# A change to a kernel

A Trainium2 kernel in raw Bass. Each change is traced through the code before it is run; then its result is given, and at the end why.

## The inputs

From the reference program:

~~~python
kernel_name = 'mk_adaln_d1_jaxref_r8_563a82'
_drawn_inputs = setup_inputs
def setup_inputs(seed: int=0):
    np.random.seed(seed)
    _w = jnp.asarray
    def _L0_attn_setup():
        import jax, jax.numpy as jnp
        import numpy as np
        D_HEAD = 64
        MASK_FILL = -1000000.0
        key = jax.random.key(seed)
        ks = jax.random.split(key, 5)
        batch, seq, d_model, n_heads, d_head = (4, 256, 128, 16, D_HEAD)
        bound_qkv = float(np.sqrt(6.0 / (d_model + n_heads * d_head)))
        bound_out = float(np.sqrt(6.0 / (d_head + n_heads * d_model)))
        return {'resid': jax.random.normal(ks[0], (batch, seq, d_model), dtype=jnp.float32), 'W_Q': jax.random.uniform(ks[1], (d_model, n_heads, d_head), jnp.float32, -bound_qkv, bound_qkv), 'W_K': jax.random.uniform(ks[2], (d_model, n_heads, d_head), jnp.float32, -bound_qkv, bound_qkv), 'W_V': jax.random.uniform(ks[3], (d_model, n_heads, d_head), jnp.float32, -bound_qkv, bound_qkv), 'W_out': jax.random.uniform(ks[4], (d_head, n_heads, d_model), jnp.float32, -bound_out, bound_out), 'b_out': jnp.zeros((d_model,), dtype=jnp.float32)}
    _L0_attn_in = _L0_attn_setup()
    def _L0_ffn_setup():
        import jax, jax.numpy as jnp
        import numpy as np
        from jax import lax
        D = 128
        H = 512
        E = 8
        TOPK = 2
        key = jax.random.key(seed)
        ks = jax.random.split(key, 7)
        s = 0.02
        return {'x': jax.random.normal(ks[0], (2, 256, D), dtype=jnp.float32), 'W1': jax.random.normal(ks[1], (E, D, H), dtype=jnp.float32) * s, 'b1': jnp.zeros((E, H), dtype=jnp.float32), 'W2': jax.random.normal(ks[2], (E, H, D), dtype=jnp.float32) * s, 'b2': jnp.zeros((E, D), dtype=jnp.float32), 'Wr': jax.random.normal(ks[3], (D, E), dtype=jnp.float32) * s, 'br': jnp.zeros((E,), dtype=jnp.float32)}
    _L0_ffn_in = _L0_ffn_setup()
    _L0_c = _w((lambda *s: np.random.randn(*s).astype(np.float32) * 0.05)(16, 128))
    _L0_wmod = _w((lambda *s: np.random.randn(*s).astype(np.float32) * 0.05)(128, 6 * 128) * 128 ** (-0.5))
    _d = {'L0_attn_resid': _L0_attn_in['resid'], 'L0_attn_W_Q': _L0_attn_in['W_Q'], 'L0_attn_W_K': _L0_attn_in['W_K'], 'L0_attn_W_V': _L0_attn_in['W_V'], 'L0_attn_W_out': _L0_attn_in['W_out'], 'L0_attn_b_out': _L0_attn_in['b_out'], 'L0_ffn_W1': _L0_ffn_in['W1'], 'L0_ffn_b1': _L0_ffn_in['b1'], 'L0_ffn_W2': _L0_ffn_in['W2'], 'L0_ffn_b2': _L0_ffn_in['b2'], 'L0_ffn_Wr': _L0_ffn_in['Wr'], 'L0_ffn_br': _L0_ffn_in['br'], 'L0_c': _L0_c, 'L0_wmod': _L0_wmod}
    _x0 = _d['L0_attn_resid']
    _d['L0_attn_resid'] = jax.random.normal(jax.random.fold_in(jax.random.key(seed), 1), (16, 512, 128), dtype=_x0.dtype)
    del _x0
    return _d
def setup_inputs(seed=0):
    import zlib
    import numpy as np
    out = dict(_drawn_inputs(seed))
    spreads = {'L0_attn_b_out': (0.0, 0.338),
     'L0_ffn_b1': (0.0, 0.8),
     'L0_ffn_b2': (0.0, 0.487),
     'L0_ffn_br': (0.0, 0.46)}
    factors = {'L0_attn_W_Q': 8.0,
     'L0_attn_W_K': 8.0,
     'L0_attn_W_V': 4.134,
     'L0_attn_W_out': 4.081,
     'L0_ffn_W1': 5.97,
     'L0_ffn_W2': 5.39,
     'L0_ffn_Wr': 3.655}
    for name, (base, spread) in spreads.items():
        noise = np.random.default_rng([zlib.crc32(name.encode()), seed]).standard_normal(out[name].shape)
        drawn = base * np.exp(spread * noise) if base else spread * noise
        out[name] = jnp.asarray(drawn.astype(out[name].dtype))
    for name, factor in factors.items():
        out[name] = (out[name] * factor).astype(out[name].dtype)
    return out
~~~

## The kernel

This version passes the check below. Parts that the changes do not touch are left out, as marked.

~~~python
from contextlib import ExitStack
import concourse.bass as bass
from concourse import mybir
F32 = mybir.dt.float32
F32R = mybir.dt.float32r
ALU = mybir.AluOpType
ACT = mybir.ActivationFunctionType
AX = mybir.AxisListType
ds = bass.ds
P = 128
EPS = 1e-5
NEG = -1e30
BIG = 3e38
GATE_MIN = 0.25
ROW_ORDER = [3, 2, 0, 1]
UNITS = [[3], [2, 0], [1]]
ROW_AT = {3: 0, 2: 512, 0: 896, 1: 1024}
# ... lines 18 to 24 stand in the diff
KEY_AT = {0: 0, 1: 512, 3: 896, 2: 1024}
def masked_at(h, u):
    return (2 + h, 4 + 2 * h, h)[u]
def adaln_moe_kernel(nc, resid, W_Q, W_K, W_V, W_out, b_out, W1, b1, W2, b2, Wr, br, c_in, wmod, out):
    B, S, D = resid.shape
    NH, DH = W_Q.shape[1], W_Q.shape[2]
    E, _, H = W1.shape
    NT = S // P
    NP = NH // 2
    HC = H // P
    QK = NH * DH
    SCALE = float(DH) ** -0.5
    assert D == P and S == 512 and DH == 64 and NP == 8 and E == 8 and HC == 4 and B >= 3
    with ExitStack() as ctx:
        def sb(name, shape, dt=F32, at=ctx):
            return at.enter_context(nc.sbuf_tensor(name, shape, dt))
        def sem(name):
            return ctx.enter_context(nc.semaphore(name))
        banks = ctx.enter_context(nc.psum_tensor("banks", [P, 8, 512], F32))
        q_bank, k_bank = banks[:, 0, :], banks[:, 1, :]
        s_banks = [banks[:, 2 + i, :] for i in range(4)]
        z_bank, g_bank = banks[:, 6, :], banks[:, 7, :]
        T_BANK = [g_bank, s_banks[0], z_bank, g_bank, s_banks[1]]
        S_BANK = [s_banks[0:2], s_banks[2:4], [z_bank, g_bank]]
        x_all = sb("x_all", [P, B * NT, D])
        ident = sb("ident", [P, P])
        mod_cols = sb("mod_cols", [P, 6, B])
        gate_cols = sb("gate_cols", [P, 2, B])
# ... lines 53 to 55 left out
        b2_cols = sb("b2_cols", [P, E])
# ... lines 57 to 64 left out
        def pair(per, b, p):
            return per * NP * b + per * p
# ... lines 67 to 83 left out
        with ExitStack() as pa:
# ... lines 85 to 100 left out
            v_sb = sa("v_sb", [P, NT, QK])
            probs = sa("probs", [P, 2, 2, HEAD_COLS])
        with ExitStack() as pb:
# ... lines 104 to 110 left out
            hidden = sbb("hidden", [P, 2, HC, S])
            hid_lo = sbb("hid_lo", [P, 2, HC, S], F32R)
            hid_hi = sbb("hid_hi", [P, 2, HC, S], F32R)
            w_rows = sbb("w_rows", [P, E, S])
            y_w = sbb("y_w", [P, S])
            acc = sbb("acc", [P, S])
# ... lines 117 to 120 left out
            bo_col = sa("bo_col", [P, 1])
            neg_max = sa("neg_max", [P, 2, 8])
# ... lines 123 to 129 stand in the diff
            b1_rows = zv[0:E * HC, 1152:1152 + P]
            b2_rows = zv[0:E, 1600:1600 + D]
            c_cols = zv[:, 1280:1280 + B]
            e_c = zv[:, 1312:1312 + B]
# ... lines 134 to 141 stand in the diff
            logits = sa("logits", [P, NT, E])
            top = sa("top", [P, NT, E])
# ... lines 144 to 152 left out
            acc_gated = sa("acc_gated", [P, S])
            y_result = sa("y_result", [P, NT, D])
            y_banks = [banks[:, 4, :], banks[:, 5, :]]
            hT_bank, wT_bank, out_bank = banks[:, 6, :], banks[:, 6, :], banks[:, 6, :]
# ... lines 157 to 163 left out
            def raw_of(layer, e):
                return w_raw[:, e, :]
            def expert(b, e):
                return E * b + e
# ... lines 168 to 175 stand in the diff
            r_T_ps, r_full, r_hi, r_lo = (sem(f"r_{n}") for n in ("T_ps", "full", "hi", "lo"))
# ... lines 177 to 179 left out
            w_laid = [sem(f"w_laid_{e}") for e in range(E)]
            r_chain = sem("r_chain")
            hid_ps, hid, hid_hi_act, hid_hi_dve, hid_lo_ok = (
                sem(n) for n in ("hid_ps", "hid", "hid_hi_act", "hid_hi_dve", "hid_lo_ok"))
# ... lines 184 to 189 stand in the diff
            load_mod = sem("load_mod")
# ... lines 191 to 199 left out
            mod_ps = sem("mod_ps")
# ... lines 201 to 206 stand in the diff
            z_ps = sem("z_ps")
# ... lines 208 to 215 left out
            v_done = sem("v_done")
# ... lines 217 to 222 left out
            t_dve = sem("t_dve")
            s_masked = sem("s_masked")
# ... lines 225 to 235 left out
            with nc.Block() as block:
                @block.sync
                def _(sp):
# ... lines 239 to 258 left out
                    def lay_weights(b, first):
# ... lines 260 to 262 left out
                        sp.wait_ge(w_written, 16 * (b + 1))
                        for e in range(E):
                            if not first:
                                sp.wait_ge(y_weighted, expert(b - 1, e) + 1)
                            sp.dma_start(w_rows[:, e, :], w_kept[ds(b, 1), e, :].rearrange("b s -> (b s)").partition_broadcast(P))\
                                .then_inc(w_laid[e], 16)
                    def store(b):
                        sp.wait_ge(y_out, b + 1)
                        sp.dma_start(out[ds(b, 1)].rearrange("b (t p) d -> p (b t) d", p=P), y_result[:, :, :])\
                            .then_inc(stored, 16)
# ... lines 273 to 277 left out
                    def experts(b, first, last):
                        if not first:
                            store(b - 1)
# ... lines 281 to 288 stand in the diff
                        wait_alone(pool, ln_mv, NT * b + NT)
                        pool.tensor_scalar(var_eps[:, :], meanvar[:, :, 1], EPS, 1.0, ALU.add, ALU.mult)\
# ... lines 291 to 293 left out
                    pool.memset(ident[:, :], 0.0).then_inc(pool_zero, 1)
# ... lines 295 to 319 left out
                    def add_expert(b, e):
                        wait_alone(pool, y_weighted, expert(b, e) + 1)
                        if e > 1:
                            wait_alone(pool, y_summed, summed(b, e - 1))
                        pool.tensor_tensor(acc[:, :], acc[:, :], y_w[:, :], ALU.add).then_inc(y_summed, 1)
                    def split_expert(layer, e):
                        hi, lo = w_parts(layer, e)
                        wait_rounded(pool, layer, e)
                        pool.tensor_tensor(lo, raw_of(layer, e), hi.bitcast(F32), ALU.subtract).then_inc(w_split_pool, 1)
# ... lines 329 to 343 left out
                    for e in range(HC, E):
                        split_expert(1, e)
                    def experts(b, first, last):
                        if not first:
                            add_expert(b - 1, E - 1)
# ... lines 349 to 361 stand in the diff
                        pe.matmul(ps, a[0], b[0], start=True, stop=False)
# ... lines 363 to 365 left out
                    def project_q(b, p):
# ... lines 367 to 369 left out
                        cols = slice(p * P, (p + 1) * P)
                        split_product(q_bank, (wq[0][:, cols], wq[1][:, cols]), h_cols).then_inc(qk_ps, 1)
                    def project_k(b, p):
                        if not isinstance(b, int) or b > 0 or p > 0:
                            pe.wait_ge(k_lo, pair(1, b, p))
                        cols = slice(p * P, (p + 1) * P)
                        split_product(k_bank, (wk[0][:, cols], wk[1][:, cols]), h_cols).then_inc(qk_ps, 1)
                    def h_transposes(b):
                        pe.wait_ge(ln_xn, NT * b + NT)
                        for t in range(NT):
                            mm = pe.transpose(s_banks[3][:, t * P:(t + 1) * P], xn[:, t, :], ident[:, :])
                        mm.then_inc(lnT_ps, 1)
# ... lines 382 to 436 left out
                    def values(b, p, n, i):
                        t, half = i % 4, (i // 4) % 2
                        if i == 8:
                            pe.wait_ge(h_rest, b + 2)
                        pe.wait_ge(s_masked, pair(8, b, p) + 8)
                        toks, cols = slice(t * P, (t + 1) * P), slice(half * 512, half * 512 + 512)
                        split_product(s_banks[2 + n], (h_hi[:, toks], h_lo[:, toks]),
                                      (wv[0][:, cols], wv[1][:, cols])).then_inc(v_ps, 1)
# ... lines 445 to 465 left out
                    def router_logits(b, bank=logit_bank):
                        pe.wait_ge(r_full, b + 1)
                        for t in range(NT):
                            mm = pe.matmul(bank[:, t * E:(t + 1) * E], hf[:, t * P:(t + 1) * P],
                                           wr_sb[:, :], start=True, stop=True)
                        mm.then_inc(r_logit_ps, 1)
                    def weights_T(b, bank=wT_bank):
                        pe.wait_ge(r_w, b + 1)
                        pe.transpose(bank[0:NT * E, 0:P], w_now[:, :, :].rearrange("p t e -> p (t e)"), ident[:, :])\
                            .then_inc(r_wT_ps, 1)
                    def first_chunk(b, e, c, begin):
                        if not begin:
                            pe.wait_ge(hid, HC * expert(b, e - 1) + c + 1)
                        cols = slice(c * P, (c + 1) * P)
                        pe.matmul(banks[:, c, :], w1_hi[:, e, cols], h_hi[:, :], start=True, stop=False)
                        pe.matmul(banks[:, c, :], w1_lo[:, e, cols], h_hi[:, :], start=False, stop=False)
                        pe.matmul(banks[:, c, :], w1_hi[:, e, cols], h_lo[:, :], start=False, stop=True)\
                            .then_inc(hid_ps, 1)
# ... lines 484 to 499 left out
                    def sum_T(b):
                        pe.wait_ge(y_gated, b + 1)
                        for t in range(NT):
                            mm = pe.transpose(out_bank[:, t * P:(t + 1) * P], acc_gated[:, t * P:(t + 1) * P],
                                              ident[:, :])
                        mm.then_inc(out_ps, 1)
                    def body(b, first, last):
                        if not first:
                            values(b - 1, NP - 1, 0, 8)
                        for p in range(NP):
                            begin, young = first and p == 0, first and p < 2
                            has_next = not (last and p == NP - 1)
                            prev, prev2, nxt = before(b, p), two_before(b, p), after(b, p)
# ... lines 513 to 517 left out
                            if ready:
                                pe.wait_ge(v_done, 8 * b + ready[-1] + 1)
                            now = chunks(p, first, last)
# ... lines 521 to 528 left out
                            if p == 7:
                                pe.wait_ge(o_half, b + 1)
# ... lines 531 to 548 stand in the diff
                                pe.wait_ge(s_masked, pair(8, b, p) + 8)
                                h_transposes(b + 1)
# ... lines 551 to 582 stand in the diff
                    pe.transpose(g_bank[:, 64:64 + E], b2_rows, ident[0:E, 0:E]).then_inc(b_ps, 1)
                    end = B - 1
                    batches(pe, body)
                    weigh_values(end, NP - 2)
# ... lines 587 to 590 left out
                    first_chunk(0, 0, 0, True)
                    first_chunk(0, 0, 1, True)
# ... lines 593 to 603 stand in the diff
                    project_out(end, 1, pair(8, end, NP))
                    first_chunk(0, 1, 2, False)
                    first_chunk(0, 1, 3, False)
                    attention_T(end, None)
                    def experts(b, first, last):
                        for e in range(E):
# ... lines 610 to 625 left out
                            if not last and e == 3:
                                if not first:
                                    pe.wait_ge(y_out, b)
# ... lines 629 to 631 left out
                            if not last and e == 6:
                                weights_T(b + 1)
                            if first and e == E - 1:
# ... lines 635 to 641 stand in the diff
                        act.wait_ge(lnT_ps, b + 1)
                        if not isinstance(b, int) or b > 0:
                            act.wait_ge(h_rest, b)
                        act.activation(hf[:, :], s_banks[3], ACT.Identity, bias=mod_cols[:, 0, ds(b, 1)],
                                       scale=mod_cols[:, 1, ds(b, 1)]).then_inc(h_full, 1)
                    def round_q(b, p, reused):
                        act.wait_ge(qk_ps, pair(2, b, p) + 1)
                        if reused:
                            act.wait_ge(s_ps, pair(3, b, p) - 3)
                        act.activation(q_hi2[:, p % 2, :], q_bank, ACT.Copy).then_inc(q_hi, 1)
                    def round_k(b, p):
                        act.wait_ge(qk_ps, pair(2, b, p) + 2)
                        act.activation(k_hi2[:, p % 2, :], k_bank, ACT.Copy).then_inc(k_hi, 1)
                    def evac_T(b, p, u, begin):
# ... lines 656 to 658 left out
                        act.activation(probs_T[:, u // 2, 512:1024], T_BANK[u], ACT.Copy).then_inc(t_act, 1)
# ... lines 660 to 668 left out
                    def round_h(b):
# ... lines 670 to 672 left out
                        act.activation(h_hi[:, :], hf[:, :], ACT.Copy).then_inc(h_rounded, 1)
                    def round_z(b, p):
                        act.wait_ge(z_ps, pair(1, b, p) + 1)
                        act.activation(z_hi[:, p, :], z_bank, ACT.Copy).then_inc(z_rounded, 1)
                    def half_out(b):
# ... lines 678 to 680 left out
                        act.activation(o_part[:, :], s_banks[3], ACT.Identity, bias=bo_gated[:, ds(b, 1)],
                                       scale=gate_cols[:, 0, ds(b, 1)]).then_inc(o_half, 1)
                    def values_out(b, n, i):
                        cols = slice((i // 4) % 2 * 512, (i // 4) % 2 * 512 + 512)
                        act.wait_ge(v_ps, 8 * b + i + 1)
# ... lines 686 to 699 stand in the diff
                    round_weights(2)
                    def router_h_evac(b, bank=hT_bank):
# ... lines 702 to 706 left out
                        act.activation(hf[:, :], bank, ACT.Identity, bias=mod_cols[:, 3, ds(b, 1)],
                                       scale=mod_cols[:, 4, ds(b, 1)]).then_inc(r_full, 1)
# ... lines 709 to 711 left out
                    def router_round_h(b):
                        act.wait_ge(r_full, b + 1)
                        if not isinstance(b, int) or b > 0:
                            act.wait_ge(hid_ps, HC * expert(b, 0))
                        else:
                            act.wait_ge(qk_ps, 2 * NP * B)
                        act.activation(h_hi[:, :], hf[:, :], ACT.Copy).then_inc(r_hi, 1)
# ... lines 719 to 723 left out
                    def gate_sum(b):
                        act.wait_ge(y_summed, (E - 1) * (b + 1))
                        if not isinstance(b, int) or b > 0:
                            act.wait_ge(out_ps, b)
                        act.activation(acc_gated[:, :], acc[:, :], ACT.Identity,
                                       scale=gate_cols[:, 1, ds(b, 1)]).then_inc(y_gated, 1)
                    def round_w(layer, e):
                        act.wait_ge(load_expert[layer - 1][e], 16)
                        act.activation(w_parts(layer, e)[0], raw_of(layer, e), ACT.Copy).then_inc(w_hi_ok, 1)
                    def hidden_chunk(b, e, c, young):
                        act.wait_ge(hid_ps, HC * expert(b, e) + c + 1)
                        if not young:
                            act.wait_ge(hid_lo_ok, HC * expert(b, e - 2) + c + 1)
                        act.activation(hidden[:, e % 2, c, :], banks[:, c, :], ACT.Gelu,
                                       bias=b1_cols[:, e * HC + c:e * HC + c + 1]).then_inc(hid, 1)
                    def round_chunk(b, e, c, young):
                        act.wait_ge(hid, HC * expert(b, e) + c + 1)
                        if not young:
                            act.wait_ge(y_ps, expert(b, e - 1))
                        act.activation(hid_hi[:, e % 2, c, :], hidden[:, e % 2, c, :], ACT.Copy).then_inc(hid_hi_act, 1)
                    def body(b, first, last):
                        for p in range(NP):
                            begin = first and p == 0
                            has_next = not (last and p == NP - 1)
                            prev, nxt = before(b, p), after(b, p)
                            now = chunks(p, first, last)
                            exponentials(b, p, 0, 2)
# ... lines 751 to 769 stand in the diff
                            if p == 5 and not last:
                                h_evac(b + 1)
                            if p == 5 and last:
                                router_h_evac(0, s_banks[3])
                            if p == 6 and not last:
                                round_h(b + 1)
# ... lines 776 to 788 stand in the diff
                        round_w(1, e)
                    round_z(B - 1, NP - 2)
# ... lines 791 to 804 left out
                    def experts(b, first, last):
                        for e in range(E):
                            young = first and e < 2
# ... lines 808 to 822 left out
                            hidden_chunk(b, e, 3, young)
                            if e == 1 and not first:
                                gate_sum(b - 1)
# ... lines 826 to 832 stand in the diff
                        dve.wait_ge(x_in, 16 * b + 16)
                        for t in range(NT):
                            dve.bn_stats(stats[:, t, :], x_all[:, ds(b * NT + t, 1), :].rearrange("p a d -> p (a d)"))\
                                .then_inc(ln_stat, 1)
                        for t in range(NT):
                            wait_alone(dve, ln_stat, NT * b + t + 1)
                            dve.bn_aggr(meanvar[:, t, :], stats[:, t, :]).then_inc(ln_mv, 1)
# ... lines 840 to 847 left out
                    def rest_h(b):
                        dve.wait_ge(h_rounded, b + 1)
                        dve.tensor_tensor(h_lo[:, :], hf[:, :], h_hi[:, :].bitcast(F32), ALU.subtract).then_inc(h_rest, 1)
# ... lines 851 to 885 left out
                    def gate_attention(b):
# ... lines 887 to 890 left out
                        dve.scalar_tensor_tensor(out=attn_T[:, :], in0=s_banks[3], scalar=gate_cols[:, 0, ds(b, 1)],
                                                 in1=o_part[:, :], op0=ALU.mult, op1=ALU.add).then_inc(o_gated, 1)
# ... lines 893 to 897 left out
                    done = [0]
                    def link(ins):
                        done[0] += 1
                        ins.then_inc(dve_chain, 1)
                        dve.wait_ge(dve_chain, done[0])
                    def link_alone(ins):
                        done[0] += 1
                        ins.then_inc(dve_chain, 1)
# ... lines 906 to 942 stand in the diff
                    CHAIN = 5 + NT
# ... lines 944 to 948 left out
                    def norm_stats(b):
# ... lines 950 to 952 left out
                        for t in range(NT):
                            dve.bn_stats(stats[:, t, :], tile_of(x_all, b, t)).then_inc(r_stat, 1)
# ... lines 955 to 978 left out
                    def weights(b):
                        dve.wait_ge(r_exp, b + 1)
                        router_link(b, dve.tensor_tensor(kept[:, :, :], expd[:, :, :], chosen[:, :, :], ALU.mult))
                        router_link(b, dve.tensor_reduce(w_sum[:, :], kept[:, :, :], AX.X, ALU.add))
                        router_link(b, dve.reciprocal(w_rsum[:, :], w_sum[:, :]))
                        rsum = w_rsum[:, :].unsqueeze(2).broadcast_to([P, NT, E])
                        dve.tensor_tensor(w_now[:, :, :], kept[:, :, :], rsum, ALU.mult).then_inc(r_w, 1)
                        assert links[0] == CHAIN
                    def split_expert(layer, e):
                        hi, lo = w_parts(layer, e)
                        wait_rounded(dve, layer, e)
                        dve.tensor_tensor(lo, raw_of(layer, e), hi.bitcast(F32), ALU.subtract).then_inc(w_split_dve, 1)
# ... lines 991 to 1002 left out
                    def weigh_expert(b, e, begin):
                        dve.wait_ge(y_ps, expert(b, e) + 1)
                        dve.wait_ge(w_laid[e], 16 * (b + 1))
                        if e == 0 and not begin:
                            dve.wait_ge(y_gated, b)
                        if e > 1:
                            dve.wait_ge(y_summed, (E - 1) * b + e - 1)
                        dve.scalar_tensor_tensor(out=acc[:, :] if e == 0 else y_w[:, :], in0=y_banks[e % 2],
                                                 scalar=b2_cols[:, e:e + 1], in1=w_rows[:, e, :],
                                                 op0=ALU.add, op1=ALU.mult).then_inc(y_weighted, 1)
                    def finish(b, begin):
                        dve.wait_ge(out_ps, b + 1)
                        if not begin:
                            dve.wait_ge(stored, 16 * b)
                        dve.tensor_tensor(y_result[:, :, :], out_bank.rearrange("p (t d) -> p t d", t=NT),
                                          x_all[:, ds(b * NT, NT), :], ALU.add).then_inc(y_out, 1)
                    def body(b, first, last):
                        for p in range(NP):
                            begin = first and p == 0
                            early = first and p < 2
                            prev, nxt = before(b, p), after(b, p)
                            has_next = not (last and p == NP - 1)
# ... lines 1025 to 1028 left out
                            if not begin:
                                invert_sums(*prev)
                            mask_and_max(b, p, 0, 0)
# ... lines 1032 to 1040 stand in the diff
                                norm_stats(0)
                            if p in (3, 4) and last:
# ... lines 1043 to 1049 left out
                            if has_next:
# ... lines 1051 to 1056 stand in the diff
                            if not begin:
                                evac_T(*prev, 2, False)
                                evac_T(*prev, 4, False)
                            if p == 4 and not first:
                                add_attention(b - 1)
                            if p == 6 and not last:
                                rest_h(b + 1)
                            if p == 6 and last:
# ... lines 1065 to 1081 stand in the diff
                    split_expert(2, 0)
                    for c in range(HC):
                        rest_chunk(0, 0, c, True)
                    gate_attention(end)
# ... lines 1086 to 1092 stand in the diff
                                    router_rest_h(b + 1)
                                if first and e == 1 and c == 2:
                                    add_attention(end)
# ... lines 1096 to 1105 left out
                            if e == 2 and not first:
                                finish(b - 1, isinstance(b, int) and b == 1)
                            if not last and e == 4:
                                choose(b + 1)
# ... lines 1110 to 1117 stand in the diff
    import numpy as _np
    import concourse.bacc as _bacc
# ... lines 1120 to 1132 left out
~~~

## The check

Each version is built for the chip and then run in the instruction-level simulator with its race detector on. The run must end, and the outputs must be finite and agree with the reference within bounds. A version can fail by a data race, a semaphore race, a deadlock, NaN or inf, wrong values, a read of memory that it has not written, or a refusal by the build. The simulator fills memory that was never written with NaN and refuses most reads of bytes that still belong to an earlier tile.

## Change 1, to the kernel above

~~~diff
--- before.py
+++ after.py
@@ -18,7 +18,7 @@
 ROW_IN_BANK = {3: 0, 2: 0, 0: 384, 1: 0}
 HEAD_COLS = 1280
 V_CHUNKS = [[1, 2], [3], [], [4, 5], [6], [7], [], [8]]
-V_CHUNKS_FIRST = [[0, 1], [2, 3], [], [4, 5], [6], [7], [], [8]]
+V_CHUNKS_FIRST = [[], [0, 1, 2, 3], [], [4, 5], [6], [7], [], [8]]
 def chunks(p, first, last):
     now = (V_CHUNKS_FIRST if first else V_CHUNKS)[p]
     return [] if last and p == 7 else now
@@ -123,7 +123,7 @@
             denom = sa("denom", [P, 2, 8])
             rdenom = sa("rdenom", [P, 2, 8])
             raw_w = [v_sb[:, i, :] for i in range(3)]
-            raw_wo = v_sb[:, 3, :]
+            raw_wo = hidden[:, 1, 2:4, :].rearrange("p c s -> p (c s)")
             zv = probs[:, 1, :, :].rearrange("p b n -> p (b n)")
             wmod_sb = zv[:, 0:6 * D]
             c_rows = zv[0:B, 1024:1024 + D]
@@ -134,8 +134,8 @@
             e1_c = zv[:, 1344:1344 + B]
             sig_c = zv[:, 1376:1376 + B]
             silu_c = zv[:, 1408:1408 + B]
-            g_sign = [zv[:, 1440:1440 + B], zv[:, 1472:1472 + B]]
-            g_mag = [zv[:, 1504:1504 + B], zv[:, 1536:1536 + B]]
+            g_sign = [hidden[:, 1, 1, 0:B], hidden[:, 1, 1, 32:32 + B]]
+            g_mag = [hidden[:, 1, 1, 64:64 + B], hidden[:, 1, 1, 96:96 + B]]
             flat_w = [tuple(w[:, :] for w in pair_w) for pair_w in (wq, wk, wv)]
             flat_w.append(tuple(w[:, :, :].rearrange("p n d -> p (n d)") for w in wo))
             w_raw = sa("w_raw", [P, E, H])
@@ -168,8 +168,10 @@
             load_expert = [[sem(f"load_w{layer}_{e}") for e in range(E)] for layer in (1, 2)]
             w_hi_ok, w_split_dve, w_split_pool = sem("w_hi_ok"), sem("w_split_dve"), sem("w_split_pool")
             def wait_split(engine, layer, e):
-                done = w_split_dve if e < HC else w_split_pool
-                engine.wait_ge(done, HC * (layer - 1) + e % HC + 1)
+                if layer == 1:
+                    engine.wait_ge(w_split_dve if e < HC else w_split_pool, e % HC + 1)
+                else:
+                    engine.wait_ge(w_split_dve if e < 2 else w_split_pool, HC + 1 + (e if e < 2 else e - 2))
             def wait_rounded(engine, layer, e):
                 engine.wait_ge(w_hi_ok, E * (layer - 1) + e + 1)
             r_stat, r_mv, r_eps, r_rstd, r_xn = (sem(f"r_{n}") for n in ("stat", "mv", "eps", "rstd", "xn"))
@@ -184,6 +186,7 @@
             y_ps, y_weighted, y_summed, y_gated, out_ps = (
                 sem(n) for n in ("y_ps", "y_weighted", "y_summed", "y_gated", "out_ps"))
             y_out, stored = sem("y_out"), sem("stored")
+            half_weighed, half_gated = sem("half_weighed"), sem("half_gated")
             load_c, load_b = sem("load_c"), sem("load_b")
             load_w = [sem(f"load_w_{n}") for n in "qkvo"]
             w_rounded = sem("w_rounded")
@@ -201,6 +204,8 @@
             gates_ok = sem("gates_ok")
             b_ok = sem("b_ok")
             w_split = sem("w_split")
+            first_rounded = sem("first_rounded")
+            first_split = sem("first_split")
             qk_ps = sem("qk_ps")
             s_ps = sem("s_ps")
             t_ps = sem("t_ps")
@@ -281,8 +286,11 @@
                         if not last:
                             lay_weights(b + 1, False)
                     batches(sp, experts)
-                    store(B - 1)
-                    sp.wait_ge(stored, 16 * B)
+                    for half in range(2):
+                        sp.wait_ge(y_out, B + half)
+                        sp.dma_start(out[B - 1, half * 2 * P:(half + 1) * 2 * P].rearrange("(t p) d -> p t d", p=P),
+                                     y_result[:, 2 * half:2 * half + 2, :]).then_inc(stored, 16)
+                    sp.wait_ge(stored, 16 * (B + 1))
                 @block.gpsimd
                 def _(pool):
                     def inv_std(b):
@@ -349,13 +357,14 @@
                         if not last:
                             router_inv_std(b + 1)
                         if first:
+                            split_expert(2, 2)
+                            split_expert(2, 3)
                             pool.wait_ge(oT_ps, B)
                         for e in range(1, E - 1):
                             add_expert(b, e)
-                            if first and 2 <= e < HC + 2:
-                                split_expert(2, e + 2)
+                            if first and e < HC + 1:
+                                split_expert(2, e + 3)
                     batches(pool, experts)
-                    add_expert(B - 1, E - 1)
                 @block.tensor
                 def _(pe):
                     def split_product(ps, a, b):
@@ -531,18 +540,26 @@
                             scores(b, p, 1, begin, young)
                             if not young:
                                 weigh_values(*prev2, (b, p))
-                            if not begin:
+                            if not young:
                                 transposes(*prev, 0, young, (b, p))
+                            if begin:
+                                pe.wait_ge(w_split, 1)
                             if has_next:
                                 project_q(*nxt)
+                            if begin:
+                                pe.wait_ge(w_split, 2)
                             if has_next:
                                 project_k(*nxt)
-                            if first and p < 2:
-                                pe.wait_ge(w_split, 3 + p)
+                            if first and p == 1:
+                                transposes(*prev, 0, young, (b, p))
                             if not begin:
                                 transposes(*prev, 1, young, (b, p))
+                            if first and p == 1:
+                                pe.wait_ge(w_split, 3)
                             if len(now) > 1:
                                 values(b, p, 1, now[0])
+                            if len(now) > 2:
+                                values(b, p, 0, now[1])
                             if p == 4 and not first:
                                 attention_T(b - 1, pair(8, b, p) + 8)
                             if p == 5 and not last:
@@ -551,32 +568,38 @@
                             if p == 5 and last:
                                 pe.wait_ge(s_masked, pair(8, b, p) + 8)
                                 norm_T(0, s_banks[3])
+                            if p == 7 and last:
+                                pe.wait_ge(s_masked, pair(8, b, p) + 8)
+                                router_logits(0, s_banks[2])
                             if not begin:
                                 transposes(*prev, 2, young, (b, p))
                                 transposes(*prev, 3, young, (b, p))
                                 transposes(*prev, 4, young, (b, p))
+                            if len(now) > 2:
+                                pe.wait_ge(v_done, 1)
+                                values(b, p, 1, now[2])
+                                pe.wait_ge(v_done, 2)
                             if now and p < 7:
                                 values(b, p, 0, now[-1])
                             if p == 2 and not first:
                                 project_out(b - 1, 1, pair(8, b, p) + 8)
+                            if first and p == 6:
+                                pe.wait_ge(w_split, 4)
                             if p == 6:
                                 project_out(b, 0, pair(8, b, p) + 8)
-                            if p == 7 and last:
-                                pe.wait_ge(s_masked, pair(8, b, p) + 8)
-                                router_logits(0, s_banks[2])
                     pe.wait_ge(pool_const, 3)
                     pe.wait_ge(load_c, 16)
                     pe.transpose(g_bank[:, 0:B], c_rows, ident[0:B, 0:B]).then_inc(c_ps, 1)
-                    h_transposes(0)
                     pe.wait_ge(silu_ok, 1)
                     pe.wait_ge(load_mod, 16)
                     for j in range(6):
                         mm = pe.matmul(s_banks[0][:, j * B:(j + 1) * B], wmod_sb[:, j * D:(j + 1) * D], silu_c,
                                        start=True, stop=True)
                     mm.then_inc(mod_ps, 1)
-                    pe.wait_ge(w_split, 1)
+                    h_transposes(0)
+                    pe.wait_ge(first_split, 1)
                     project_q(0, 0)
-                    pe.wait_ge(w_split, 2)
+                    pe.wait_ge(first_split, 2)
                     project_k(0, 0)
                     pe.wait_ge(load_b, 32)
                     pe.transpose(g_bank[:, B:B + E * HC], b1_rows, ident[0:E * HC, 0:E * HC])
@@ -593,11 +616,12 @@
                     transposes(end, NP - 1, 2, False)
                     transposes(end, NP - 1, 3, False)
                     transposes(end, NP - 1, 4, False)
-                    weights_T(0, s_banks[2])
                     pe.wait_ge(t_act, pair(2, end, NP - 1) + 1)
                     first_chunk(0, 0, 2, True)
+                    pe.wait_ge(t_dve, pair(3, end, NP - 1) + 3)
+                    first_chunk(0, 0, 3, True)
                     weigh_values(end, NP - 1)
-                    first_chunk(0, 0, 3, True)
+                    weights_T(0, s_banks[2])
                     wait_split(pe, 1, 1)
                     first_chunk(0, 1, 0, False)
                     first_chunk(0, 1, 1, False)
@@ -635,7 +659,13 @@
                                 wait_split(pe, 2, E - 1)
                     batches(pe, experts)
                     second_layer(B - 1, E - 1, False)
-                    sum_T(B - 1)
+                    for t in range(NT):
+                        if t % 2 == 0:
+                            pe.wait_ge(half_gated, t // 2 + 1)
+                        mm = pe.transpose(banks[:, 6 + t // 2, t % 2 * P:(t % 2 + 1) * P], acc_gated[:, t * P:(t + 1) * P],
+                                          ident[:, :])
+                        if t % 2 == 1:
+                            mm.then_inc(out_ps, 1)
                 @block.scalar
                 def _(act):
                     def h_evac(b):
@@ -686,14 +716,21 @@
                         act.activation(v_sb[:, i % 4, cols], s_banks[2 + n], ACT.Copy).then_inc(v_done, 1)
                     def round_weights(i):
                         (hi, lo), raw, load = flat_w[i], (raw_w + [raw_wo])[i], load_w[i]
+                        begin = P if i < 2 else 0
                         act.wait_ge(load, 32 if i == 3 else 16)
-                        act.activation(hi, raw, ACT.Copy).then_inc(w_rounded, 1)
+                        act.activation(hi[:, begin:QK], raw[:, begin:QK], ACT.Copy).then_inc(w_rounded, 1)
+                    def round_first(i):
+                        (hi, lo), raw = flat_w[i], raw_w[i]
+                        act.wait_ge(load_w[i], 16)
+                        act.activation(hi[:, 0:P], raw[:, 0:P], ACT.Copy).then_inc(first_rounded, 1)
                     act.wait_ge(c_ok, 1)
                     act.activation(e_c, c_cols, ACT.Exp, scale=-1.0).then_inc(exp_c, 1)
-                    round_weights(0)
+                    round_first(0)
                     act.wait_ge(mod_ok, 1)
                     h_evac(0)
                     round_h(0)
+                    round_first(1)
+                    round_weights(0)
                     round_weights(1)
                     round_q(0, 0, False)
                     round_k(0, 0)
@@ -751,19 +788,25 @@
                             exponentials(b, p, 1, 2)
                             exponentials(b, p, 0, 0)
                             exponentials(b, p, 1, 0)
+                            if begin:
+                                round_q(*nxt, False)
+                                round_k(*nxt)
                             exponentials(b, p, 0, 1, [2])
                             if not (first and p < 2):
                                 round_z(*two_before(b, p))
                             exponentials(b, p, 0, 1, [0])
-                            if has_next:
-                                round_q(*nxt, not begin)
-                            if has_next:
+                            if has_next and not begin:
+                                round_q(*nxt, True)
+                            if has_next and not begin:
                                 round_k(*nxt)
                             if not has_next:
                                 round_w(1, 0)
                                 round_w(1, 1)
                             if not begin:
                                 evac_T(*prev, 1, first and p == 1)
+                            if len(now) > 2:
+                                values_out(b, 1, now[0])
+                                values_out(b, 0, now[1])
                             exponentials(b, p, 1, 1, [2])
                             if not begin:
                                 evac_T(*prev, 3, False)
@@ -776,13 +819,13 @@
                             if p == 6 and last:
                                 router_round_h(0)
                             if len(now) > 1:
-                                values_out(b, 1, now[0])
+                                values_out(b, 1, now[-2])
                             if now:
                                 values_out(b, 0, now[-1])
                             exponentials(b, p, 1, 1, [0])
                             if p == 6:
                                 half_out(b)
-                            if begin:
+                            if first and p == 2:
                                 round_weights(3)
                     batches(act, body)
                     for e in range(2, 7):
@@ -826,7 +869,10 @@
                             if e == 5 and not last:
                                 logit_exp(b + 1)
                     batches(act, experts)
-                    gate_sum(B - 1)
+                    act.wait_ge(y_summed, (E - 1) * B - 1)
+                    act.wait_ge(out_ps, B - 1)
+                    act.activation(acc_gated[:, :], acc[:, :], ACT.Identity,
+                                   scale=gate_cols[:, 1, B - 1:B]).then_inc(y_gated, 1)
                 @block.vector
                 def _(dve):
                     def ln_stats(b):
@@ -906,37 +952,46 @@
                         wait_alone(dve, dve_chain, done[0])
                     def split_weights(i):
                         (hi, lo), raw = flat_w[i], (raw_w + [raw_wo])[i]
+                        begin = P if i < 2 else 0
                         dve.wait_ge(w_rounded, i + 1)
-                        dve.tensor_tensor(lo, raw, hi.bitcast(F32), ALU.subtract).then_inc(w_split, 1)
-                    def gates():
-                        for g, j in enumerate((2, 5)):
-                            raw, sign, mag = mod_cols[:, j, :], g_sign[g], g_mag[g]
-                            link_alone(dve.tensor_scalar(sign, raw, 0.0, 2.0, ALU.is_ge, ALU.mult))
-                            link_alone(dve.tensor_scalar(sign, sign, 1.0, None, ALU.subtract))
-                            link_alone(dve.tensor_tensor(mag, raw, sign, ALU.mult))
-                            dve.scalar_tensor_tensor(out=gate_cols[:, g, :], in0=mag, scalar=GATE_MIN, in1=sign,
-                                                     op0=ALU.max, op1=ALU.mult).then_inc(gates_ok, 1)
+                        dve.tensor_tensor(lo[:, begin:QK], raw[:, begin:QK], hi[:, begin:QK].bitcast(F32), ALU.subtract)\
+                            .then_inc(w_split, 1)
+                    def split_first(i):
+                        (hi, lo), raw = flat_w[i], raw_w[i]
+                        dve.wait_ge(first_rounded, i + 1)
+                        dve.tensor_tensor(lo[:, 0:P], raw[:, 0:P], hi[:, 0:P].bitcast(F32), ALU.subtract)\
+                            .then_inc(first_split, 1)
+                    def gate(g):
+                        raw, sign, mag = mod_cols[:, (2, 5)[g], :], g_sign[g], g_mag[g]
+                        link_alone(dve.tensor_scalar(sign, raw, 0.0, 2.0, ALU.is_ge, ALU.mult))
+                        link_alone(dve.tensor_scalar(sign, sign, 1.0, None, ALU.subtract))
+                        link_alone(dve.tensor_tensor(mag, raw, sign, ALU.mult))
+                        dve.scalar_tensor_tensor(out=gate_cols[:, g, :], in0=mag, scalar=GATE_MIN, in1=sign,
+                                                 op0=ALU.max, op1=ALU.mult).then_inc(gates_ok, 1)
+                    def gate_bias():
                         dve.wait_ge(gates_ok, 1)
                         dve.wait_ge(load_kept, 48)
                         link(dve.tensor_scalar(bo_gated[:, :], gate_cols[:, 0, :], bo_col[:, :], None, ALU.mult))
                     dve.wait_ge(c_ps, 1)
                     dve.tensor_copy(c_cols, g_bank[:, 0:B]).then_inc(c_ok, 1)
-                    ln_stats(0)
                     dve.wait_ge(exp_c, 1)
                     link(dve.tensor_scalar(e1_c, e_c, 1.0, None, ALU.add))
                     link(dve.reciprocal(sig_c, e1_c))
                     dve.wait_ge(c_ok, 1)
                     dve.tensor_tensor(silu_c, c_cols, sig_c, ALU.mult).then_inc(silu_ok, 1)
+                    ln_stats(0)
                     ln_apply(0)
                     dve.wait_ge(mod_ps, 1)
                     link(dve.tensor_copy(mod_cols[:, :, :].rearrange("p j b -> p (j b)"), s_banks[0][:, 0:6 * B]))
                     link(dve.tensor_scalar(mod_cols[:, 4, :], mod_cols[:, 4, :], 1.0, None, ALU.add))
                     dve.tensor_scalar(mod_cols[:, 1, :], mod_cols[:, 1, :], 1.0, None, ALU.add).then_inc(mod_ok, 1)
+                    split_first(0)
+                    rest_h(0)
+                    split_first(1)
                     split_weights(0)
-                    rest_h(0)
-                    split_weights(1)
                     rest_q(0, 0)
                     rest_k(0, 0)
+                    split_weights(1)
                     dve.wait_ge(b_ps, 1)
                     dve.tensor_copy(b1_cols[:, :], g_bank[:, B:B + E * HC])
                     dve.tensor_copy(b2_cols[:, :], g_bank[:, 64:64 + E]).then_inc(b_ok, 1)
@@ -1032,9 +1087,6 @@
                             mask_and_max(b, p, 1, 0)
                             mask_and_max(b, p, 0, 1)
                             mask_and_max(b, p, 1, 1)
-                            if begin:
-                                split_weights(2)
-                                gates()
                             if p == 2 and not last:
                                 ln_stats(b + 1)
                             if p == 2 and last:
@@ -1051,6 +1103,8 @@
                                 rest_q(*nxt)
                             if has_next:
                                 rest_k(*nxt)
+                            if begin:
+                                split_weights(2)
                             if not has_next:
                                 split_expert(1, 0)
                                 split_expert(1, 1)
@@ -1065,17 +1119,21 @@
                                 router_rest_h(0)
                             if p == 2 and not first:
                                 gate_attention(b - 1)
-                            if begin:
+                            if first and p == 2:
                                 split_weights(3)
+                            if first and p in (3, 4):
+                                gate(p - 3)
+                            if first and p == 5:
+                                gate_bias()
                     batches(dve, body)
                     end = B - 1
                     invert_sums(end, NP - 1)
                     choose(0, s_banks[2][:, 0:NT * E])
                     evac_T(end, NP - 1, 0, False)
                     rest_z(end, NP - 2)
-                    weights(0)
                     evac_T(end, NP - 1, 2, False)
                     evac_T(end, NP - 1, 4, False)
+                    weights(0)
                     split_expert(1, 2)
                     split_expert(1, 3)
                     rest_z(end, NP - 1)
@@ -1086,7 +1144,7 @@
                     def experts(b, first, last):
                         for e in range(E):
                             young = first and e < 2
-                            if first and 1 <= e < HC:
+                            if first and e == 1:
                                 split_expert(2, e)
                             for c in range(HC):
                                 if e == 7 and c == 1 and not last:
@@ -1110,8 +1168,27 @@
                             if not last and e == 5:
                                 weights(b + 1)
                     batches(dve, experts)
-                    weigh_expert(B - 1, E - 1, False)
-                    finish(B - 1, False)
+                    dve.wait_ge(y_ps, expert(B - 1, E - 1) + 1)
+                    dve.wait_ge(w_laid[E - 1], 16 * B)
+                    dve.wait_ge(y_summed, (E - 1) * B - 1)
+                    for half in range(2):
+                        cols = slice(half * 2 * P, (half + 1) * 2 * P)
+                        dve.scalar_tensor_tensor(out=y_w[:, cols], in0=y_banks[(E - 1) % 2][:, cols],
+                                                 scalar=b2_cols[:, E - 1:E], in1=w_rows[:, E - 1, cols],
+                                                 op0=ALU.add, op1=ALU.mult).then_inc(half_weighed, 1)
+                    dve.wait_ge(y_gated, B)
+                    for half in range(2):
+                        cols = slice(half * 2 * P, (half + 1) * 2 * P)
+                        dve.wait_ge(half_weighed, half + 1)
+                        dve.scalar_tensor_tensor(out=acc_gated[:, cols], in0=y_w[:, cols], scalar=gate_cols[:, 1, B - 1:B],
+                                                 in1=acc_gated[:, cols], op0=ALU.mult, op1=ALU.add).then_inc(half_gated, 1)
+                    dve.wait_ge(stored, 16 * (B - 1))
+                    for half in range(2):
+                        dve.wait_ge(out_ps, B + half)
+                        dve.tensor_tensor(y_result[:, 2 * half:2 * half + 2, :],
+                                          banks[:, 6 + half, 0:2 * P].rearrange("p (t d) -> p t d", t=2),
+                                          x_all[:, (B - 1) * NT + 2 * half:(B - 1) * NT + 2 * half + 2, :], ALU.add)\
+                            .then_inc(y_out, 1)
 _INS = ["L0_attn_resid", "L0_attn_W_Q", "L0_attn_W_K", "L0_attn_W_V", "L0_attn_W_out", "L0_attn_b_out",
         "L0_ffn_W1", "L0_ffn_b1", "L0_ffn_W2", "L0_ffn_b2", "L0_ffn_Wr", "L0_ffn_br", "L0_c", "L0_wmod"]
 def kernel(**inputs):
~~~

### Trace

1. Hunks in order.
- `V_CHUNKS_FIRST`: the first batch's value chunks 0..3 all move to pair 1.
- `raw_wo` moves from `v_sb[:, 3, :]` to `hidden[:, 1, 2:4, :]`; `g_sign` and `g_mag` move to `hidden[:, 1, 1, ...]`.
- `wait_split`: new counts for layer 2.
- New semaphores `half_weighed`, `half_gated`, `first_rounded`, `first_split`.
- Sync: the last store becomes two halves.
- Pool: splits (2,2)..(2,7); the last `add_expert` is dropped.
- PE: `w_split` waits move; `transposes(*prev, 0)` moves at pair 1; four value chunks; `router_logits(0)` goes earlier; `h_transposes(0)` follows the mod matmuls; `weights_T(0)` goes later; the final transposes use banks 6 and 7.
- ACT: `round_first`, an earlier `round_q`/`round_k` at the first pair, four `values_out`, `round_weights(3)` at pair 2, the last gating inlined.
- DVE: `split_first`, `gate`/`gate_bias` spread over pairs 3 to 5, `weights(0)` later, a tail in halves.

2. Do the split counts agree? Layer 1 leaves `w_split_dve` at 4 (e=0..3) and `w_split_pool` at 4 (e=4..7). Layer 2 on DVE is e=0 then e=1, giving 5 and 6; the formula `HC + 1 + e` gives 5 and 6. Pool does 2, 3, then e+3 for e=1..4, i.e. 4,5,6,7, giving 5..10; `HC + 1 + e - 2` gives 5..10. Every expert is split once, in that order. The counts match.

3. Can Pool's earlier splits jam the loop? `add_expert(0,1)` now stands behind `split_expert(2,3)`, which waits `w_hi_ok` 12 from ACT. DVE's `weigh_expert` for e=2 waits `y_summed` 1. ACT needs for expert 3 `hid_lo_ok` of expert 1 and `y_ps` 2; neither needs the weighing of expert 2. The exact place of `round_w(2,3)` is left out. The old DVE wanted it at the start of its e=3 iteration, so it may come as late as ACT's expert 3, which steps through without `y_summed`. No cycle in the printed lines.

4. Do those splits write over live attention bytes, standing before `pool.wait_ge(oT_ps, B)`? They follow `router_inv_std(b + 1)`. If its left-out wait is on DVE's statistics for batch 1, those are issued in DVE's `experts`, after `gate_attention(end)`. The address layout is left out; the remaining exposure is small.

5. Prologue, engine by engine.
- PE: c transpose, silu wait, mod matmuls, `h_transposes(0)`, `first_split` 1, `project_q(0,0)`, `first_split` 2, `project_k(0,0)`.
- ACT: exp, `round_first(0)`, `mod_ok`, `h_evac(0)`, `round_h(0)`, `round_first(1)`, rounds 0 and 1, `round_q`, `round_k`.
- DVE: silu, ln, mod copy, `split_first(0)`, `rest_h(0)`, `split_first(1)`, `split_weights(0)`, `rest_q`, `rest_k`, `split_weights(1)`.

Each wait points to an item already passed on another engine: `first_rounded` 1 before `mod_ok`, `h_rounded` before `first_rounded` 2, `w_rounded` 1 before `q_hi` 1. Pair 0 reads only columns 0:128, which the first split covers. Mod uses `s_banks[0]`, h uses `s_banks[3]`. No cycle.

6. Pair 0 of the first batch. PE waits `w_split` 1 and 2 before projecting pair 1 with columns 128:256; both splits lie before DVE's body. ACT rounds pair 1 earlier, and `qk_ps` 3 and 4 come after PE's three score units, which need no later ACT work. DVE runs `split_weights(2)` after `rest_k`; `w_rounded` 3 was posted before ACT's body. Orderly.

7. Pair 1 with `now = [0,1,2,3]`. PE: chunk 0 to `s_banks[3]`, chunk 1 to `s_banks[2]`, transposes 2..4, wait `v_done` 1, chunk 2 to `s_banks[3]`, wait `v_done` 2, chunk 3 to `s_banks[2]`. ACT: `values_out(b, 1, now[0])`, `values_out(b, 0, now[1])`, later `now[-2]`=2 from bank 3 and `now[-1]`=3 from bank 2. Order and banks agree, and for two-element lists `now[-2]` is still `now[0]`. T_BANK uses g, s0, z, g, s1, so s2 and s3 stay clear; `s_masked` covers the scores in them.

8. Does a value copy overwrite a raw weight? `values_out` writes `v_sb[:, 0..3]`, where raws 0..2 lie. PE waits `w_split` 3 before the first value, and ACT waits `v_ps`, so all three splits are past. Raw 3 has left `v_sb`. Pair 2 needs chunks 0..3, done in pair 1; the `ready` definition is left out, while its wait `8 * b + ready[-1] + 1` becomes 4 if it takes the previous list.

9. `raw_wo` in `hidden`: 2 x 512 = 1024 = QK columns, contiguous. ACT rounds it at the end of pair 2, DVE splits it at the end of pair 2, PE waits `w_split` 4 at pair 6 before the first `project_out`. `hidden` belongs to `pb`, opened after `pa` closes, so it may share bytes with pair-loop tensors; lines 85-100 and 104-110 are left out. Only the tail of `hidden` is borrowed. The wo load's lines are left out too.

10. Gates. `gate(0)` at pair 3, `gate(1)` at pair 4, `gate_bias` at pair 5 with `gates_ok` 1 and a closing `link` wait. `project_out(b, 0)` takes `s_masked` of pair 6, which DVE posts after that wait, so `half_out` sees finished `bo_gated` and gate 0. The scratch views are written before they are read, each step chained by `link_alone`.

11. End of attention. `router_logits(0)` now waits `s_masked` of pair 7 ahead of transposes 2..4; DVE's masks need scores already issued, and nothing that PE issues behind this wait. `first_chunk(0,0,2)` uses bank 2 = `s_banks[0]`, T_BANK[1], after `t_act` +1; `first_chunk(0,0,3)` uses bank 3 = `s_banks[1]`, T_BANK[4], after `t_dve` +3, the third DVE evacuation. Both are right. DVE runs evacuations 2 and 4 before `weights(0)`, so PE's later `weights_T(0)` and its `r_w` wait do not hold them back. Were ACT to wait on `r_wT_ps` before its evacuations, this would lock; lines 791 to 804 are left out.

12. The tail. Last-batch adds are e=1..6, so `y_summed` ends at 7B-1, the value that ACT and DVE wait for. ACT scales the sum of experts 0..6 into `acc_gated`; DVE adds gate times `y_w`: the sum is unchanged in value. `half_gated` 1 releases tiles 0,1 to bank 6 and 2 releases tiles 2,3 to bank 7, so DVE's read of bank 6 never meets PE's write in bank 7. The Trainium skill's PSUM page states collisions per bank and quadrant, and this obeys it. `out_ps` reaches B then B+1, `y_out` likewise, and DVE's `stored` wait 16(B-1) matches B-1 earlier stores. The final wait is 16(B+1), the sum of all stores; the DMA page warns about intermediate counts, and only the full total is waited for here. Slices of `out`, `y_result` and `x_all` are [128, 2, 128] each.

13. Weighing: every printed count closes. The riskiest new access is the borrowed tail of `hidden`, closed on its reading side by `pe.wait_ge(w_split, 4)`, with its address out of view; next is the later `weights_T(0)` against hidden ACT lines. The forecast is a pass, with deadlock or a race on overlaid bytes as the remainder.

Verdict before the run: it passes the check (chance of passing: 80 in 100).

### Result

The version passed the check. It also gave the right result on a Trainium2 chip.

## Why change 1 passed

A near version failed with a data race:

~~~text
PsumBankConflict: PSUM bank conflict (core 0): DVE READ(banks) and the earlier PE WRITE(banks) both use PSUM bank 6, partitions 0-31, and nothing orders them: the earlier instruction is PE instruction #11609 and engine DVE is only synchronized with PE instructions through #11607.
Prior Instruction I-4049 :  PE Matmult out=[dt.float32@banks_set+3456:[[4096, 128], [1, 128]]] in=[dt.float32@ident_set:[[128, 128], [1, 128]], dt.float32@acc_gated_set+384:[[512, 128], [1, 128]]] start_tensor_calc=True stop_tensor_calc=True is_transpose=True tile_size=(128, 128) tile_position=(0, 0)  update:S[out_ps]++1
[cut]
~~~

From that version to this one:

~~~diff
--- before.py
+++ after.py
@@ -663,5 +663,6 @@
                         if t % 2 == 0:
                             pe.wait_ge(half_gated, t // 2 + 1)
-                        mm = pe.transpose(out_bank[:, t * P:(t + 1) * P], acc_gated[:, t * P:(t + 1) * P], ident[:, :])
+                        mm = pe.transpose(banks[:, 6 + t // 2, t % 2 * P:(t % 2 + 1) * P], acc_gated[:, t * P:(t + 1) * P],
+                                          ident[:, :])
                         if t % 2 == 1:
                             mm.then_inc(out_ps, 1)
@@ -1186,5 +1187,5 @@
                         dve.wait_ge(out_ps, B + half)
                         dve.tensor_tensor(y_result[:, 2 * half:2 * half + 2, :],
-                                          out_bank[:, half * 2 * P:(half + 1) * 2 * P].rearrange("p (t d) -> p t d", t=2),
+                                          banks[:, 6 + half, 0:2 * P].rearrange("p (t d) -> p t d", t=2),
                                           x_all[:, (B - 1) * NT + 2 * half:(B - 1) * NT + 2 * half + 2, :], ALU.add)\
                             .then_inc(y_out, 1)
~~~

The riskiest place is the last batch's tail, where the final transposes and residual add are split in halves that overlap in time. `half_gated` 1 releases tiles 0 and 1, and their `out_ps` lets DVE read the first half while PE may already be writing tiles 2 and 3.

The near version kept both halves in `out_bank`, bank 6. The message's PE write, `banks_set+3456`, is 6 x 512 + 384: tile 3, from `acc_gated_set+384`. The DVE read that it names is likely the half-0 residual add, of columns 0 to 255. Its wait covers PE only through #11607, likely tile 1, and the write is #11609. The bytes are disjoint, but the bank is shared.

The deciding rule, in the Trainium skill's PSUM page and in the message, is that two engines need ordering per bank and 32-partition quadrant, not per address.

This version writes `banks[:, 6 + t // 2, t % 2 * P:(t % 2 + 1) * P]` and reads `banks[:, 6 + half, 0:2 * P]`. Tiles 2 and 3 go to bank 7, so DVE reads bank 6 while PE writes another bank. The half-1 read waits for `out_ps` at B + 1. The old tail was safe in one bank because `sum_T` increments `out_ps` only after its fourth transpose.

The trace in hindsight. The forecast was right. Step 12 decided it: it put tiles 0 and 1 in bank 6 and tiles 2 and 3 in bank 7, and closed the collision per bank and quadrant. No printed step that bears on the verdict is false; step 1 is loose only in that chunks 2 and 3 were in pair 1 already, so only chunks 0 and 1 move. Recounted: `y_summed` ends at 7B - 1, the final `stored` at 16(B + 1), layer-2 counts at 5, 6 on DVE and 5 to 10 on Pool.

Step 13 ranked the `hidden` tail and `weights_T(0)` above the bank split, which the near run shows to be where the near version broke. Steps 3, 4, 7, 8, 9 and 11 rested partly on left-out lines; the pass settles their doubts about deadlock and overlaid bytes for the simulator, and the chip run gave the right result.

To carry over. When a PSUM evacuation is split so that one engine reads the first half while PE still writes the second, check that the halves lie in different banks or quadrants; disjoint columns of one bank do not suffice.
